# A change to a kernel

A Trainium2 kernel in raw Bass. Each change is traced through the code before it is run; then its result is given, and at the end why.

## The inputs

From the reference program:

~~~python
kernel_name = 'mk_decoder_postln_d2_seqx_r4_9d2732'
~~~

The reference program's inputs, by name, type and shape:

~~~text
x: float32 [4, 512, 256]
ctx_512: float32 [4, 1601, 128]
L0_attn_in_proj_weight: float32 [768, 256]
L0_attn_in_proj_bias: float32 [768]
L0_attn_out_proj_weight: float32 [256, 256]
L0_attn_out_proj_bias: float32 [256]
L0_xattn_Wq: float32 [256, 256]
L0_xattn_bq: float32 [256]
L0_xattn_Wk: float32 [128, 256]
L0_xattn_bk: float32 [256]
L0_xattn_Wv: float32 [128, 256]
L0_xattn_bv: float32 [256]
L0_ffn_w_router: float32 [16, 256]
L0_ffn_gate_up_proj: float32 [16, 256, 1024]
L0_ffn_down_proj: float32 [16, 512, 256]
L0_ffn_w_gate: float32 [512, 256]
L0_ffn_w_up: float32 [512, 256]
L0_ffn_w_down: float32 [256, 512]
L1_attn_wq_w: float32 [256, 256]
L1_attn_wq_b: float32 [256]
L1_attn_wk_w: float32 [256, 256]
L1_attn_wk_b: float32 [256]
L1_attn_wv_w: float32 [256, 256]
L1_attn_wv_b: float32 [256]
L1_attn_wo_w: float32 [256, 256]
L1_attn_wo_b: float32 [256]
L1_xattn_Wq: float32 [256, 256]
L1_xattn_bq: float32 [256]
L1_xattn_Wk: float32 [128, 256]
L1_xattn_bk: float32 [256]
L1_xattn_Wv: float32 [128, 256]
L1_xattn_bv: float32 [256]
L1_xattn_Wo: float32 [256, 256]
L1_xattn_bo: float32 [256]
L1_ffn_Wq: float32 [256, 256]
L1_ffn_routers: float32 [255, 256]
L1_ffn_leaf_keys: float32 [256, 256]
L1_ffn_leaf_values: float32 [256, 256]
L1_ffn_Wout_w: float32 [256, 256]
L1_ffn_Wout_b: float32 [256]
~~~

## The kernel

This version passes the check below. Parts that the changes do not touch are left out, as marked.

~~~python
from contextlib import ExitStack
import numpy as np
import concourse.bass as bass
from concourse import mybir
F32 = mybir.dt.float32
BF16 = mybir.dt.bfloat16
I32 = mybir.dt.int32
ALU = mybir.AluOpType
ACT = mybir.ActivationFunctionType
AX = mybir.AxisListType.X
P = 128
B, L, D = 4, 512, 256
N = B * L
T = N // P
TB = L // P
KD = D // P
H, HD = 16, 16
CTX, CD = 1601, 128
CT = -(-CTX // P)
E, F = 16, 512
FC = F // P
BANK = 512
EPS = 1e-5
SCALE = HD ** -0.5
G = 4
GROUPS = B * H // G
VW = 32
K_PARTS = (0, 1, 2, 0, 1, 0)
Q_PARTS = (0, 0, 0, 1, 1, 2)
QK_ROWS = HD * len(K_PARTS)
# ... lines 31 to 37 left out
class Tail:
    def __init__(self, env, c, name, banks, tiles, kc, behind=0, inputs=True):
        self.env, self.tiles, self.kc, self.banks, self.behind = env, tiles, kc, banks, behind
        self.tc = tc = len(tiles(0))
        self.ring = ring = TB // tc
        self.shared = banks[0] == banks[2]
        sb, sem = env.alloc(c)
# ... lines 45 to 62 left out
    def ps(self, which, c):
        width = 2 * BANK // self.ring
# ... lines 65 to 105 left out
    def dve_sum(self, dve, c, biased=True):
# ... lines 107 to 110 left out
        dve.tensor_tensor(self.r[:, c % self.ring, :, :], self.ps(1, c).rearrange("p (t n) -> p t n", t=self.tc),
                          self.x_chunk(c), ALU.add).then_inc(self.s_r, 1)
    def dve_stats(self, dve, c, ready=None):
# ... lines 114 to 122 left out
        dve.tensor_scalar(self.ve[:, u, :], self.mv[:, u, :, 1], EPS, None, ALU.add).then_inc(self.s_ve, 1)
# ... lines 124 to 143 left out
    def act_out(self, act, c):
# ... lines 145 to 147 left out
        width = self.tc * P
        for k in range(KD):
            last = act.activation(xT[:, k], self.ps(2, c)[:, k * width:(k + 1) * width].rearrange("p (t n) -> p t n", n=P),
                                  ACT.Copy)
        last.then_inc(self.s_xT, 1)
def slot_runs(slots):
    runs = []
    for i, j in enumerate(slots):
# ... lines 156 to 161 left out
    return runs
class Split:
    def __init__(self, env, c, name, width, bias, dst, slots, ring, rope=None, width_of=None):
        self.env, self.width, self.bias, self.dst, self.rope, self.ring = env, width, bias, dst, rope, ring
        self.width_of = width_of or (lambda n: width)
        self.slots, self.per = slots, len(slot_runs(slots(0)))
        sb, sem = env.alloc(c)
# ... lines 169 to 176 stand in the diff
        self.s_whole = sem(name + "_whole")
        self.s_hi = sem(name + "_hi")
        self.s_rest = sem(name + "_rest")
        self.s_mid = sem(name + "_mid")
        self.s_lo = sem(name + "_lo")
        self.s_out = [sem(f"{name}_out{u}") for u in range(ring)]
    def freed(self, pe, n):
        pe.wait_ge(self.s_rot if self.rope else self.s_rest, n + 1)
    def act_hi(self, act, n, ps):
        u = n % self.ring
        if n >= self.ring:
            act.wait_ge(self.s_out[u], 16 * self.per * (n // self.ring))
        if self.rope:
            act.wait_ge(self.s_whole, n + 1)
            act.activation(self.parts[:, u, 0, 0:self.width_of(n)], self.whole[:, u, :], ACT.Copy).then_inc(self.s_hi, 1)
        else:
            act.wait_ge(self.s_full, n + 1)
            act.activation(self.parts[:, u, 0, 0:self.width_of(n)], ps, ACT.Identity, bias=self.bias(n)).then_inc(self.s_hi, 1)
    def act_mid(self, act, n):
# ... lines 196 to 206 stand in the diff
        u = n % self.ring
        dve.wait_ge(self.s_hi, n + 1)
        if n >= self.ring:
            dve.wait_ge(self.s_lo, n - self.ring + 1)
        if self.rope:
            dve.tensor_tensor(self.rest[:, u, 0:self.width_of(n)], self.whole[:, u, :], self.parts[:, u, 0, 0:self.width_of(n)],
                              ALU.subtract).then_inc(self.s_rest, 1)
        else:
            dve.scalar_tensor_tensor(self.rest[:, u, 0:self.width_of(n)], ps, self.bias(n), self.parts[:, u, 0, 0:self.width_of(n)],
                                     ALU.add, ALU.subtract).then_inc(self.s_rest, 1)
    def pool_whole(self, pool, n):
        u = n % self.ring
# ... lines 219 to 225 stand in the diff
        pool.tensor_tensor(self.parts[:, u, 2, 0:self.width_of(n)], self.rest[:, u, 0:self.width_of(n)], self.parts[:, u, 1, 0:self.width_of(n)],
                           ALU.subtract).then_inc(self.s_lo, 1)
    def sp_out(self, sp, n):
        sp.wait_ge(self.s_lo, n + 1)
        dst = self.dst(n)
        for s0, slots, j, same in slot_runs(self.slots(n)):
            src = self.parts[:, n % self.ring, j:j + (1 if same else slots), 0:self.width_of(n)]
            if same:
                src = src.to_broadcast([P, slots, self.width_of(n)])
            sp.dma_start(dst[:, s0:s0 + slots, :], src).then_inc(self.s_out[n % self.ring], 16)
    def sp_end(self, sp, blocks):
        for u in range(self.ring):
            sp.wait_ge(self.s_out[u], 16 * self.per * ((blocks - u + self.ring - 1) // self.ring))
class Values:
    def __init__(self, env, c, name, items, bias, dst):
        self.env, self.items, self.bias, self.dst = env, items, bias, dst
        sb, sem = env.alloc(c)
        self.v = sb(name + "_v", [P, 2, 4, H * VW], F32)
        self.s_zero = sem(name + "_zero")
        self.s_ones = sem(name + "_ones")
        self.s_full = sem(name + "_vfull")
        self.s_read = sem(name + "_vread")
        self.s_v = sem(name + "_v")
        self.s_out = [sem(f"{name}_vout{u}") for u in range(2)]
        self.sent = [0, 0]
        self.sent_before = []
        for n, (b, kts, rows) in enumerate(items):
            self.sent_before.append(self.sent[n % 2])
            self.sent[n % 2] += 16 * len(kts)
    def pool_init(self, pool):
# ... lines 256 to 258 left out
        pool.memset(v.rearrange("p (h w) -> p h w", w=VW)[:, :, HD:HD + 1], 1.0).then_inc(self.s_ones, 1)
    def dve_copy(self, dve, n, ps):
        b, kts, rows = self.items[n]
# ... lines 262 to 265 left out
        if n >= 2:
            dve.wait_ge(self.s_out[n % 2], self.sent_before[n])
        out = self.v[0:rows, n % 2, 0:k, :].rearrange("p k (h w) -> p (k h) w", w=VW)[:, :, 0:HD]
        src = ps[0:rows, 0:k * D].rearrange("p (k n) -> p k n", k=k)
# ... lines 270 to 272 left out
        last.then_inc(self.s_v, 1)
    def act_copy(self, act, n, ps):
        b, kts, rows = self.items[n]
# ... lines 276 to 279 left out
        if n >= 2:
            act.wait_ge(self.s_out[n % 2], self.sent_before[n])
        out = self.v[0:rows, n % 2, 0:k, :].rearrange("p k (h w) -> p (k h) w", w=VW)[:, :, 0:HD]
        act.activation(out, ps[0:rows, 0:k * D].rearrange("p (h d) -> p h d", d=HD), ACT.Copy).then_inc(self.s_read, 1)
    def pool_bias(self, pool, n):
        b, kts, rows = self.items[n]
# ... lines 286 to 289 left out
        last.then_inc(self.s_v, 1)
    def sp_out(self, sp, n):
        b, kts, rows = self.items[n]
        sp.wait_ge(self.s_v, n + 1)
        for i, kt in enumerate(kts):
            sp.dma_start(self.dst[b * G:(b + 1) * G, kt * P:kt * P + rows, :].rearrange("g p n -> p g n"),
                         self.v[0:rows, n % 2, i, :].rearrange("p (g n) -> p g n", g=G)).then_inc(self.s_out[n % 2], 16)
    def sp_end(self, sp):
        for u in range(2):
            sp.wait_ge(self.s_out[u], self.sent[u])
def l0_attn(nc, env):
# ... lines 301 to 310 left out
    with ExitStack() as c_:
        sb, sem = env.alloc(c_)
# ... lines 313 to 316 left out
        val = Values(env, c_, "xv", vitems, w["x_bv"], env.vx)
# ... lines 318 to 349 left out
        with nc.Block() as block:
            @block.sync
            def _(sp):
                sp.dma_start(env.cf[:, 0:CF_FIRST], env.d["cf"][:, 0:CF_FIRST]).then_inc(s_const, 16)
                for c in range(TB):
                    for k in range(KD):
                        sp.dma_start(env.xT[:, k, :].rearrange("p (s c n) -> p s c n", s=B, c=TB)[:, :, c, :],
                                     env.d["xT"].rearrange("(k p) (s c n) -> k c p s n", p=P, s=B, c=TB)[k][c]
                                     ).then_inc(s_xT[c], 16)
                for b in range(B):
                    sp.dma_start(env.ctxT[:, b * CTX:(b + 1) * CTX], env.d["ctxT"][:, b * CTX:(b + 1) * CTX]).then_inc(s_c[b], 16)
                    if b == 0:
                        sp.dma_start(env.x[:, :, :], env.d["x"].rearrange("(t p) n -> p t n", p=P)).then_inc(s_x, 16)
                sp.dma_start(env.cf[:, CF_FIRST:CF], env.d["cf"][:, CF_FIRST:CF]).then_inc(s_wc, 16)
                for p in range(PAIRS):
                    keys.sp_out(sp, p)
                    val.sp_out(sp, p)
                keys.sp_end(sp, PAIRS)
                val.sp_end(sp)
                sp.wait_ge(s_wc, 16 * (len(env.loads["c"]) + 1))
                sp.wait_ge(s_zd, 16 * -(-ETILES // ZR))
            @block.tensor
            def _(pe):
# ... lines 373 to 393 left out
                def pair(p):
# ... lines 395 to 405 left out
                    vb, kts, rows = vitems[p]
                    pe.wait_ge(s_c[vb], 16)
                    if p >= 1:
                        pe.wait_ge(val.s_read, p)
# ... lines 410 to 413 left out
                    last.then_inc(val.s_full, 1)
# ... lines 415 to 418 left out
                pe.wait_ge(s_wa, 16 * (len(env.loads["a"]) - 2))
# ... lines 420 to 440 left out
            def _(act):
                for n, (dst, src) in enumerate(env.loads["a"]):
                    act.dma_start(dst, src).then_inc(s_wa if n >= 2 else s_w0, 16)
                for dst, src in env.loads["c"]:
                    act.dma_start(dst, src).then_inc(s_wc, 16)
# ... lines 446 to 454 left out
                def pair(p):
                    if p == 0:
                        act.wait_ge(s_wa, 16 * (len(env.loads["a"]) - 2))
# ... lines 458 to 485 left out
            def _(pool):
# ... lines 487 to 494 left out
                pool.wait_ge(s_wa, 16 * (len(env.loads["a"]) - 2))
# ... lines 496 to 508 left out
            def _(dve):
# ... lines 510 to 568 left out
                dve.scalar_tensor_tensor(bparts[:, :], brow[:, 1, :], env.ident[0:3, 2:3], brow[:, 0, :],
                                         ALU.mult, ALU.add).then_inc(s_bp, 1)
# ... lines 571 to 573 left out
def l0_xattn(nc, env):
# ... lines 575 to 579 left out
    env.logits = M_PS[:, P:P + T * E]
    NQ = B * KD
    with ExitStack() as c_:
        sb, sem = env.alloc(c_)
# ... lines 584 to 602 left out
        s_q = sem("c0_q")
# ... lines 604 to 628 left out
        with nc.Block() as block:
            @block.sync
            def _(sp):
                full = (CT - 1) * P
                for b in range(B):
                    sp.dma_start(ctx_sb[:, b, 0:CT - 1, :],
                                 env.d["ctx"][b, 0:full, :].rearrange("(k p) n -> p k n", p=P)).then_inc(s_c[b], 16)
                    sp.dma_start(ctx_sb[0:ctx_rows(CT - 1), b, CT - 1, :], env.d["ctx"][b, full:CTX, :]).then_inc(s_c[b], 16)
            @block.tensor
            def _(pe):
                def half(n):
                    b, m = divmod(n, KD)
                    if n >= 4:
                        pe.wait_ge(s_q, n - 3)
# ... lines 643 to 646 left out
                def fold(b):
                    pe.wait_ge(s_q, KD * (b + 1))
# ... lines 649 to 654 left out
                def scores(t):
                    b = t // TB
                    pe.wait_ge(s_pr, t) if t >= 1 else pe.wait_ge(s_q, NQ)
# ... lines 658 to 664 left out
                def turn(t, n):
# ... lines 666 to 674 left out
                    for kt in range(k0, k1):
                        rows = ctx_rows(kt)
# ... lines 677 to 679 left out
                def values(t):
# ... lines 681 to 687 left out
                    for n, (k0, k1) in enumerate(ROUNDS):
                        pe.wait_ge(s_pTa, 2 * t + n + 1)
                        for kt in range(k0, k1):
                            rows = ctx_rows(kt)
# ... lines 692 to 737 left out
            def _(act):
                for n in range(NQ):
                    b, m = divmod(n, KD)
                    act.wait_ge(s_qps, n + 1)
                    act.activation(qT[:, m, b * L:(b + 1) * L], bank(n % 4), ACT.Identity,
                                   bias=w["c0_bq"][:, m:m + 1]).then_inc(s_q, 1)
                def turned(t, n):
# ... lines 745 to 750 left out
                    if n == 1:
                        rows = ctx_rows(CT - 1)
# ... lines 753 to 771 left out
            def _(pool):
                for t in range(T):
                    last = pool.tensor_tensor(env.x[:, t, :], env.x[:, t, :], w["c0_bv"], ALU.add)
                last.then_inc(s_xb, 1)
                for t in range(T):
                    pool.wait_ge(s_ve, t + 1)
                    pool.tensor_tensor(rstd[:, :], ve[:, :], env.mhalf[:, 0:1], ALU.pow).then_inc(s_rstd, 1)
            @block.vector
            def _(dve):
# ... lines 781 to 791 left out
                def shift(t):
                    dve.wait_ge(s_sps, t + 1)
                    dve.tensor_reduce(mxs[:, t:t + 1], S_PS[:, 0:CTX], AX, ALU.max).then_inc(s_mx, 1)
# ... lines 795 to 797 left out
                def norm(t):
# ... lines 799 to 803 left out
                    dve.scalar_tensor_tensor(r[:, t % 2, :], O_PS[:, 0:D], rinv[:, t:t + 1], env.x[:, t, :],
                                             ALU.mult, ALU.add).then_inc(s_r, 1)
# ... lines 806 to 808 left out
                    dve.tensor_scalar(ve[:, :], mv[:, 1:2], EPS, None, ALU.add).then_inc(s_ve, 1)
# ... lines 810 to 812 left out
                for b in range(B):
                    dve.wait_ge(s_fps, b + 1)
                    dve.tensor_copy(qk[:, b * L:(b + 1) * L], bank(4 + b % 2)).then_inc(s_f, 1)
# ... lines 816 to 818 left out
                for t in range(T + 2):
                    if 1 <= t <= T:
                        turned(t - 1)
                    if t < T:
# ... lines 823 to 829 stand in the diff
        sb, sem = env.alloc(c_)
        iota, thr, iota32 = env.iota16, env.thr16, env.iota32
        tiles = lambda c: list(range(c * TB, (c + 1) * TB))
        hT = sb("hT", [P, FC, N], F32)
        slot = sb("slot", [P, T], I32)
        xs = sb("xs", [P, T, D], F32)
# ... lines 836 to 850 left out
        silu = sb("silu", [P, 2, L], F32)
        items = [(c, f) for c in range(B) for f in range(FC)]
        ROUTE_ITEMS = 9
        def shared_pe(pe, n):
            c, f = items[n]
            if n == 0:
                pe.wait_ge(s_fw, 16 * len(env.loads["f"]))
# ... lines 858 to 877 left out
        with ExitStack() as c2:
# ... lines 879 to 897 left out
            with nc.Block() as block:
                @block.sync
                def _(sp):
                    for dst, src in env.loads["1"]:
                        sp.dma_start(dst, src).then_inc(s_l1, 16)
                    sp.wait_ge(s_l1, 16 * len(env.loads["1"]))
                @block.tensor
                def _(pe):
                    for n in range(2):
                        shared_pe(pe, n)
                    pe.wait_ge(s_cnt, 1)
                    pe.matmul(PS[:, BANK:BANK + E], env.tri, pre[:, T, :], start=True, stop=True)
                    pe.matmul(PS[:, BANK + E:BANK + 2 * E], env.ones, pre[:, T, :], start=True,
                              stop=True).then_inc(s_rank, 1)
                    for n in range(2, ROUTE_ITEMS):
                        shared_pe(pe, n)
                @block.scalar
                def _(act):
                    for dst, src in env.loads["f"]:
                        act.dma_start(dst, src).then_inc(s_fw, 16)
                    act.wait_ge(s_top, 1)
                    act.activation(en[:, :], top[:, :], ACT.Exp, scale=-1.0).then_inc(s_ex, 1)
                    for n in range(ROUTE_ITEMS):
                        shared_act(act, n)
                @block.gpsimd
                def _(pool):
                    pool.wait_ge(s_slot, 1)
                    for t in range(T):
                        pool.wait_ge(s_xs, t + 1)
                        pool.indirect_dma_start(out=env.xg, out_offset=bass.IndirectOffsetOnAxis(ap=slot[:, t:t + 1], axis=0),
                                                in_=xs[:, t, :], in_offset=None).then_inc(s_scat, 16)
                    pool.wait_ge(s_scat, 16 * T)
                @block.vector
                def _(dve):
# ... lines 932 to 955 left out
                    for t in range(T):
                        dve.tensor_scalar(xs[:, t, :], env.x[:, t, :], sg[:, t:t + 1], None, ALU.mult).then_inc(s_xs, 1)
# ... lines 958 to 973 left out
                    dve.tensor_copy(slot[:, :], sf[:, :]).then_inc(s_slot, 1)
# ... lines 975 to 981 left out
        with ExitStack() as c2:
            sb2, sem2 = env.alloc(c2)
# ... lines 984 to 1006 left out
            with nc.Block() as block:
# ... lines 1008 to 1127 left out
                def _(pool):
                    def out(j, u):
                        pool.wait_ge(s_y, j + 2)
                        pool.dma_start(env.yg_t[j], yt[:, u, :]).then_inc(s_yo[u], 16)
                    with pool.Fori(0, ETILES // R) as i:
                        for u in range(R):
                            out(i * R + u, u)
                    for j in range(ETILES // R * R, ETILES):
# ... lines 1136 to 1151 stand in the diff
            b, name, m = blocks[n]
            return w["s_b" + name][:, m:m + 1], w["s_b" + name][:, 1 - m:2 - m]
        def dst(n):
            b, name, m = blocks[n]
            return (env.qs if name == "q" else env.ks).rearrange("(b p m s) l -> b m p s l", b=B, p=P, m=KD)[b][m]
        sp_ = Split(env, c_, "sqk", L, bias, dst, lambda n: Q_PARTS if blocks[n][1] == "q" else K_PARTS, 4,
                    rope=lambda n: (env.cos, env.sin_neg if blocks[n][2] == 0 else env.sin))
        val = Values(env, c_, "sv", [(b, tuple(range(TB)), P) for b in range(B)], w["s_bv"], env.vs)
        pair = lambda item: PS[:, (4 + 2 * (item % 2)) * BANK:(6 + 2 * (item % 2)) * BANK]
        item_of = lambda n: 3 * (n // 4) + n % 4 // KD
        def item_free(pe, item):
            b, what = divmod(item - 2, 3)
            if b >= 0:
                pe.wait_ge(val.s_v, b + 1) if what == 2 else sp_.freed(pe, 4 * b + KD * what + 1)
        with nc.Block() as block:
            @block.gpsimd
            def _(pool):
                def gather(c):
                    for t in PAIR_TILES(c):
                        pool.indirect_dma_start(out=xs[:, t, :], out_offset=None, in_=env.yg,
                                                in_offset=bass.IndirectOffsetOnAxis(ap=slot[:, t:t + 1], axis=0)
                                                ).then_inc(s_ga[c], 16)
                for c in range(AHEAD):
                    gather(c)
                for c in range(STEPS):
                    if c < CHUNKS:
                        tail.pool_rstd(pool, c)
                    if c + AHEAD < CHUNKS:
                        gather(c + AHEAD)
                    if c == LAG - 2:
                        val.pool_init(pool)
                    for n in blocks_at(c):
                        sp_.pool_whole(pool, n)
                    for n in blocks_at(c - 1):
                        sp_.pool_lo(pool, n)
            @block.tensor
            def _(pe):
                for c in range(STEPS):
# ... lines 1190 to 1194 left out
                    for n in blocks_at(c):
# ... lines 1196 to 1202 left out
                        last.then_inc(sp_.s_full, 1)
                        if n % 4 == 3:
# ... lines 1205 to 1210 left out
                            last.then_inc(val.s_full, 1)
            @block.scalar
            def _(act):
                for c in range(STEPS):
                    if 2 <= c < CHUNKS + 2:
                        tail.act_out(act, c - 2)
                    for n in blocks_at(c - 1):
                        sp_.act_mid(act, n)
                    for n in blocks_at(c):
                        sp_.act_hi(act, n, None)
            @block.vector
            def _(dve):
                for c in range(STEPS):
                    if c < CHUNKS:
# ... lines 1225 to 1228 left out
                        dve.tensor_tensor(tail.r[:, u, :, :], tail.r[:, u, :, :], xs[:, 2 * c:2 * c + 2, :],
                                          ALU.add).then_inc(s_all, 1)
# ... lines 1231 to 1233 left out
                    if len(blocks_at(c - 1)) and blocks_at(c - 1)[-1] % 4 == 3:
                        b = blocks_at(c - 1)[-1] // 4
                        val.dve_copy(dve, b, pair(3 * b + 2))
                    for n in blocks_at(c):
                        m = blocks[n][2]
                        ps = pair(item_of(n))
                        sp_.dve_rot(dve, n, n - m + KD, ps[:, m * L:(m + 1) * L], ps[:, (1 - m) * L:(2 - m) * L])
                    for n in blocks_at(c - 1):
# ... lines 1242 to 1257 stand in the diff
    CUTS = -(-NK // BANK)
    KU = -(-NK // CUTS)
    units = [(h, qt, e) for h in range(G) for qt in range(TB) for e in range(CUTS)]
    keys_of = lambda qt, e: (0, (qt + 1) * P) if causal else (e * KU, min((e + 1) * KU, NK))
    R1 = 4
    U = len(units)
    EARLY = U // 2 + 2 * causal
    M_STEP = (U - EARLY) * STEPS // U + 3
    S1 = STEPS + 1
    def pos(g, n):
# ... lines 1268 to 1282 stand in the diff
        mx = sb(name + "_mx", [P, COLS], F32)
# ... lines 1284 to 1291 stand in the diff
        s_1free = sem(name + "_1free")
        s_step = sem(name + "_step")
        s_mh = sem(name + "_mh")
# ... lines 1295 to 1299 left out
        ring2 = lambda n: PS[:, (4 + n % R) * BANK:(5 + n % R) * BANK]
        O_PS = PS[:, 7 * BANK:8 * BANK]
        ONE = QK_ROWS
# ... lines 1303 to 1320 stand in the diff
                        sp.dma_start(Qst[ONE + e:ONE + e + 1, u, :, :].rearrange("p h (t n) -> p (h t) n", n=P),
# ... lines 1322 to 1334 stand in the diff
                        maxima(g * S1 + (1 + M_POS), (u + 1) % R)
                        reload(g, u)
                for g in range(ROUNDS * R, GROUPS - 1):
                    maxima(g * S1 + (1 + M_POS), (g + 1) % R)
                    if g + R < GROUPS:
                        reload(g, g % R)
            @block.gpsimd
            def _(pool):
                for u in range(R):
                    pool.memset(Kst[ONE:ONE + 2, u, :, :].rearrange("p h n -> p (h n)"), 1.0).then_inc(s_ones, 1)
            @block.tensor
            def _(pe):
                def unit(g, u, n, first):
                    if n == 0:
                        pe.wait_ge(s_k[u], 16 * KLOADS * (first + 1))
                        pe.wait_ge(s_q[u], 16 * (first + 1))
                    if n >= R1 or type(g) is not int or g:
# ... lines 1352 to 1355 left out
                    last = pe.matmul(o, Qst[0:QK_ROWS, u, h, qt * P:(qt + 1) * P], Kst[0:QK_ROWS, u, h, k0:k1],
# ... lines 1357 to 1381 left out
                def values(g, u, kt, first):
                    r = rows(kt)
                    if kt == 0:
                        pe.wait_ge(s_v[u], 16 * VLOADS * (first + 1))
                        pe.wait_ge(s_ot, g + 1)
                    pe.wait_ge(s_exp, g * S1 + (2 + pos(g, kt * G + G - 1)))
# ... lines 1388 to 1429 left out
            def _(act):
# ... lines 1431 to 1433 left out
                def output(g):
                    act.wait_ge(s_pv, g * KT + (R + KT))
                    act.activation(OT[:, bass.ds(g, 1), :].rearrange("p g n -> p (g n)"), O_PS, ACT.Copy).then_inc(s_ot, 1)
# ... lines 1437 to 1457 left out
                for g in range(ROUNDS * R + 1, GROUPS):
                    group(g, g % R, True, GROUPS - 1 - g)
                output(GROUPS - 1)
            @block.vector
            def _(dve):
                def maxima(g):
                    for n in range(U):
                        dve.wait_ge(s_1, g * U + (n + 1))
                        h, qt, e = units[n]
                        k0, k1 = keys_of(qt, e)
                        dve.tensor_reduce(part[:, h * TB + qt, e:e + 1], ring1(n)[:, 0:k1 - k0], AX, ALU.max).then_inc(s_1free, 1)
                    dve.wait_ge(s_1free, g * U + U)
                    dve.tensor_reduce(mx[:, :], part[:, :, :], AX, ALU.max).then_inc(s_step, 1)
                    dve.wait_ge(s_step, g * 2 + 1)
                    dve.tensor_scalar(mh[:, 0, :], mx[:, :], -1.0, None, ALU.mult).then_inc(s_step, 1)
                    dve.wait_ge(s_step, g * 2 + 2)
                    dve.scalar_tensor_tensor(mh[:, 1, :], mx[:, :], -1.0, mh[:, 0, :], ALU.mult, ALU.subtract).then_inc(s_mh, 1)
# ... lines 1475 to 1482 stand in the diff
        sb, sem = env.alloc(c_)
        tail = Tail(env, c_, name, (2, 4, 2), PAIR_TILES, KD, behind=3)
# ... lines 1485 to 1490 stand in the diff
        s_ops = sem(name + "_ops")
        s_rc = sem(name + "_rc")
        s_cx = sem(name + "_cx")
        with nc.Block() as block:
            @block.tensor
            def _(pe):
                def by_query(t):
# ... lines 1498 to 1500 left out
                    for g in range(G):
                        last = pe.transpose(PS[:, (t % 2) * BANK + g * P:(t % 2) * BANK + (g + 1) * P],
                                            OT[:, b * G + g, i * P:(i + 1) * P], env.ident)
                    last.then_inc(s_ops, 1)
                def query_block(n):
                    b, m = divmod(n, KD)
                    pe.wait_ge(tail.s_xT, TB // 2 * (b + 1))
                    if n >= 2:
                        sp_.freed(pe, n - 2)
                    for k in range(KD):
                        last = pe.matmul(Q_PS(n), w["x_wq"][:, k, m * P:(m + 1) * P], env.xT[:, k, b * L:(b + 1) * L],
                                         start=(k == 0), stop=(k == KD - 1))
                    last.then_inc(sp_.s_full, 1)
# ... lines 1514 to 1527 left out
            def _(act):
                for c in range(STEPS):
                    for n in blocks_at(c):
                        sp_.act_hi(act, n, Q_PS(n))
                    if 3 <= c < CHUNKS + 3:
                        tail.act_out(act, c - 3)
                    if c < CHUNKS:
                        tail.act_in(act, c)
                    for n in blocks_at(c):
                        sp_.act_mid(act, n)
            @block.gpsimd
            def _(pool):
                for c in range(STEPS):
                    if c < CHUNKS:
                        tail.pool_residual(pool, c, lambda t: bo)
                    if 1 <= c <= CHUNKS:
                        tail.pool_rstd(pool, c - 1)
                    for n in blocks_at(c):
                        sp_.pool_lo(pool, n)
            @block.vector
            def _(dve):
                def context(t):
# ... lines 1550 to 1553 left out
                    dve.reciprocal(rc[:, t % 2, :], o[:, :, HD:HD + 1].rearrange("p h n -> p (h n)")).then_inc(s_rc, 1)
                    dve.wait_ge(s_rc, t + 1)
                    dve.tensor_tensor(cx[:, t % 4, :].rearrange("p (h d) -> p h d", d=HD), o[:, :, 0:HD],
                                      rc[:, t % 2, :].unsqueeze(2).to_broadcast([P, H, HD]), ALU.mult).then_inc(s_cx, 1)
                for c in range(STEPS):
# ... lines 1559 to 1564 left out
                        tail.dve_sum(dve, c - 1)
                        tail.dve_stats(dve, c - 1)
                    for n in blocks_at(c):
                        sp_.dve_rest(dve, n, Q_PS(n))
# ... lines 1569 to 1577 stand in the diff
    NG = M - 1
    DEPTH = 8
    TC = 2
    with ExitStack() as c_:
        sb, sem = env.alloc(c_)
# ... lines 1583 to 1594 left out
        s_out = sem("d_out")
        with nc.Block() as block:
            @block.tensor
            def _(pe):
                for n, (a, b_, width) in enumerate((("d_wq", "d_rT", NG), ("d_lvT", "d_woT", D))):
# ... lines 1600 to 1645 left out
            def _(pool):
                for c in range(CHUNKS):
                    tail.pool_residual(pool, c, lambda t: w["d_bout"])
                for c in range(CHUNKS):
                    tail.pool_rstd(pool, c)
            @block.vector
            def _(dve):
# ... lines 1653 to 1657 left out
                def leaves(b):
# ... lines 1659 to 1662 left out
                    for level in range(1, DEPTH):
                        n = 1 << level
                        dst = leaf[:, b % 2, :, :] if level == DEPTH - 1 else lp[:, level % 2, :, 0:2 * n]
# ... lines 1666 to 1681 left out
            def _(sp):
                for c in range(CHUNKS):
                    sp.wait_ge(tail.s_xn, c + 1)
                    sp.dma_start(env.d["out"][c * TC * P:(c + 1) * TC * P, :].rearrange("(t p) n -> p t n", p=P),
                                 env.x[:, c * TC:(c + 1) * TC, :]).then_inc(s_out, 16)
                sp.wait_ge(s_out, 16 * CHUNKS)
CF = 5 * P + 2 * E + ETILES + 3 * L
CF_FIRST = 5 * P + 2 * E + ETILES
MATS = {
    "a0_in": (D, 3 * D, "a"), "a0_out": (D, D, "a"), "x_wk": (CD, D, "a"), "x_wv": (CD, D, "a"),
    "c0_wq": (D, D, "c"), "c0_wkT": (D, CD, "c"), "c0_wv": (CD, D, "c"), "f_router": (D, E, "c"),
# ... lines 1693 to 1701 stand in the diff
    env.d = d
    with ExitStack() as ctx:
        layer_sems = []
        def alloc(c):
            def sb(name, shape, dt):
                return c.enter_context(nc.sbuf_tensor(name, shape, dt))
            def sem(name, keep=False):
                handle = nc.alloc_semaphore(name)
                if not keep:
# ... lines 1711 to 1717 stand in the diff
        env.qx = scratch("qx", (B * H * QK_ROWS, L), BF16)
        env.vx = scratch("vx", (GROUPS, CTX, G * VW), F32)
        env.ks = scratch("ks", (B * H * QK_ROWS, L), BF16)
        env.qs = scratch("qs", (B * H * QK_ROWS, L), BF16)
        env.vs = scratch("vs", (GROUPS, L, G * VW), F32)
        env.xg = scratch("xg", (ETILES * P, D), F32)
        env.yg = scratch("yg", (ETILES * P, D), F32)
        env.xg_t = env.xg.rearrange("(j p) n -> j p n", p=P)
        env.yg_t = env.yg.rearrange("(j p) n -> j p n", p=P)
        env.gu_t, env.dn_t = d["f_gu"], d["f_dn"]
        psum = ctx.enter_context(nc.psum_tensor("psum", [P, 8 * BANK], F32))
        env.PS = psum[:, :]
        env.x = sb("x_sb", [P, T, D], F32)
        env.xT = sb("xT_sb", [P, KD, N], F32)
        env.cf = sb("cf_sb", [P, CF], F32)
        env.cb = sb("cb_sb", [P, 3 * P], BF16)
        mh = sb("mhalf", [P, TB], F32)
        env.mhalf = mh[:, :]
        at = 0
        parts = []
        for n in (P, P, P, P, P, E, E, ETILES, L, L, L):
            parts.append(env.cf[:, at:at + n])
# ... lines 1740 to 1746 stand in the diff
                if l == layer:
                    if k == P:
                        t = sbw(name + "_sb", [P, n], F32)
                        env.w[name] = t[:, :]
                        env.loads[layer].append((t[:, :], d[name]))
                    else:
                        t = sbw(name + "_sb", [P, k // P, n], F32)
                        env.w[name] = t
                        env.loads[layer].append((t[:, :, :], d[name].rearrange("(k p) n -> p k n", p=P)))
            if layer == "a":
                t = sbw("a0_bin_sb", [3, 3 * D], F32)
                env.w["a0_bin"] = t[:, :]
                env.loads[layer].insert(1, (t[:, :], d["a0_bin"].partition_broadcast(3)))
            for name, l in ROWS.items():
                if l == layer:
                    t = sbw(name + "_sb", [P, D], F32)
                    env.w[name] = t[:, :]
                    env.loads[layer].append((t[:, :], d[name].partition_broadcast(P)))
            for name, l in COLS.items():
                if l == layer:
                    t = sbw(name + "_sb", [P, KD], F32)
                    env.w[name] = t[:, :]
                    env.loads[layer].append((t[:, :], d[name]))
        with ExitStack() as c0:
            sbc, _ = alloc(c0)
            ctxT_sb = sbc("ctxT_sb", [CD, B * CTX], F32)
            env.ctxT = ctxT_sb
            weights("c", c0)
            with ExitStack() as c1:
                weights("a", c1)
# ... lines 1777 to 1801 stand in the diff
    f = np.zeros((P, CF), np.float32)
    i = np.arange(P)
    at = 0
# ... lines 1805 to 1808 left out
    put(np.eye(P, dtype=np.float32))
# ... lines 1810 to 1817 left out
    frac = (2 * np.arange(HD // 2) / HD).astype(np.float32)
    scale = np.power(np.float32(2500), frac).astype(np.float32)
    angle = np.arange(L).astype(np.float32)[None, :] / scale[:, None]
# ... lines 1821 to 1858 left out
~~~

## The check

Each version is built for the chip and then run in the instruction-level simulator with its race detector on. The run must end, and the outputs must be finite and agree with the reference within bounds. A version can fail by a data race, a semaphore race, a deadlock, NaN or inf, wrong values, a read of memory that it has not written, or a refusal by the build. The simulator fills memory that was never written with NaN and refuses most reads of bytes that still belong to an earlier tile. The race detector takes semaphore waits and drains, with what follows from them, as order. Queue order serves between TensorE's matmuls and transposes, except in the row-tile case below; on another engine it does not order a compute instruction's write after an earlier compute instruction's read, whatever the distance. It also counts as data races, when nothing orders them, two engines on one PSUM bank and 32-partition quadrant, reads included; two matmuls from different row tiles of one tiling mode into one bank and quadrant; and two Pool instructions in which different Q7 cores both read or both write the same 16 partitions, the cores being counted from each operand's start partition. A wait on an engine's compute instruction covers its earlier compute instructions. Most reads of SBUF or PSUM bytes last written under another tensor's name are refused, padding included.

## Change 1, to the kernel above

~~~diff
--- before.py
+++ after.py
@@ -169,8 +169,8 @@
         self.parts = sb(name + "_parts", [P, ring, 3, width], BF16)
         self.rest = sb(name + "_rest", [P, ring, width], F32)
         if rope:
-            self.ta = sb(name + "_ta", [P, ring, width], F32)
-            self.tb = sb(name + "_tb", [P, ring, width], F32)
+            self.ta = sb(name + "_ta", [P, 2, width], F32)
+            self.tb = sb(name + "_tb", [P, 2, width], F32)
             self.whole = sb(name + "_whole", [P, ring, width], F32)
         self.s_full = sem(name + "_full")
         self.s_rot = sem(name + "_rot")
@@ -196,11 +196,11 @@
         act.wait_ge(self.s_rest, n + 1)
         act.activation(self.parts[:, n % self.ring, 1, 0:self.width_of(n)], self.rest[:, n % self.ring, 0:self.width_of(n)], ACT.Copy).then_inc(self.s_mid, 1)
     def dve_rot(self, dve, n, full, ps_a, ps_b):
-        u = n % self.ring
+        u = n % 2
         ba, bb = self.bias(n)
         dve.wait_ge(self.s_full, full)
-        if n >= self.ring:
-            dve.wait_ge(self.s_whole, n - self.ring + 1)
+        if n >= 2:
+            dve.wait_ge(self.s_whole, n - 1)
         dve.scalar_tensor_tensor(self.ta[:, u, :], ps_a, ba, self.rope(n)[0], ALU.add, ALU.mult)
         dve.scalar_tensor_tensor(self.tb[:, u, :], ps_b, bb, self.rope(n)[1], ALU.add, ALU.mult).then_inc(self.s_rot, 1)
     def dve_rest(self, dve, n, ps=None):
@@ -219,7 +219,7 @@
         pool.wait_ge(self.s_rot, n + 1)
         if n >= self.ring:
             pool.wait_ge(self.s_rest, n - self.ring + 1)
-        pool.tensor_tensor(self.whole[:, u, :], self.ta[:, u, :], self.tb[:, u, :], ALU.add).then_inc(self.s_whole, 1)
+        pool.tensor_tensor(self.whole[:, u, :], self.ta[:, n % 2, :], self.tb[:, n % 2, :], ALU.add).then_inc(self.s_whole, 1)
     def pool_lo(self, pool, n):
         u = n % self.ring
         pool.wait_ge(self.s_mid, n + 1)
@@ -823,7 +823,7 @@
                         shift(t)
                     if t >= 2:
                         norm(t - 2)
-def l0_ffn(nc, env):
+def l0_ffn(nc, env, hb):
     w, PS = env.w, env.PS
     R = 3
     with ExitStack() as c_:
@@ -1136,16 +1136,19 @@
                         out(j, j % R)
                     for u in range(R):
                         pool.wait_ge(s_yo[u], 16 * ((ETILES - u + R - 1) // R))
-        combine_and_prepare(nc, env, hT, xs, slot)
-def combine_and_prepare(nc, env, hT, xs, slot):
+        env.next_layer()
+        return combine_and_prepare(nc, env, hT, xs, slot, hb)
+def combine_and_prepare(nc, env, hT, xs, slot, hb):
     w, PS = env.w, env.PS
     LAG, AHEAD = 4, 3
+    FIRST_LOAD = 12
     blocks = [(b, name, m) for b in range(B) for name in ("q", "k") for m in range(KD)]
     STEPS = LAG + len(blocks) // KD + 1
     blocks_at = lambda c: range((c - LAG) * KD, (c - LAG + 1) * KD) if 0 <= (c - LAG) * KD < len(blocks) else ()
     with ExitStack() as c_:
         _, sem = env.alloc(c_)
         tail = Tail(env, c_, "t2", (0, 0, 2), PAIR_TILES, FC, inputs=False)
+        hb.semaphores(sem, "sa")
         s_all = sem("f_all")
         s_ga = [sem(f"f_ga{c}", keep=True) for c in range(CHUNKS)]
         def bias(n):
@@ -1242,16 +1245,48 @@
                         sp_.dve_rest(dve, n)
             @block.sync
             def _(sp):
+                def load(g):
+                    hb.load_q(sp, g, g)
+                    hb.load_k(sp, g, g)
                 for n in range(len(blocks)):
+                    if n == FIRST_LOAD:
+                        sp_.sp_end(sp, 4)
+                        sp.wait_ge(val.s_out[0], val.sent_before[2])
+                        load(0)
                     sp_.sp_out(sp, n)
                     if n % 4 == 3:
                         val.sp_out(sp, n // 4)
-                sp_.sp_end(sp, len(blocks))
-                val.sp_end(sp)
-def heads_loop(nc, env, name, NK, causal, qp, kp, vp, OT):
+                for g in range(1, hb.RING):
+                    load(g)
+    def stored(sp):
+        sp_.sp_end(sp, len(blocks))
+        val.sp_end(sp)
+    return stored
+class HeadBuffers:
+    RING = 3
+    def __init__(self, env, c, name, NK, causal, qp, kp, vp, Q=None):
+        self.NK, self.causal, self.qp, self.kp, self.vp = NK, causal, qp, kp, vp
+        self.KLOADS = 1 if causal else len(K_PARTS)
+        sb, _ = env.alloc(c)
+        R = self.RING
+        self.K = sb(name + "_K", [P, R, G, NK], BF16)
+        self.Q = Q if Q is not None else sb(name + "_Q", [P, R, G, L], BF16)
+    def semaphores(self, sem, name):
+        self.s_k = [sem(f"{name}_k{u}") for u in range(self.RING)]
+        self.s_q = [sem(f"{name}_q{u}") for u in range(self.RING)]
+    def load_q(self, sp, g, u):
+        sp.dma_start(self.Q[0:QK_ROWS, u, :, :], self.qp(g)).then_inc(self.s_q[u], 16)
+    def load_k(self, sp, g, u):
+        if self.causal:
+            sp.dma_start(self.K[0:QK_ROWS, u, :, :], self.kp(g)).then_inc(self.s_k[u], 16)
+        else:
+            for j, part in enumerate(K_PARTS):
+                sp.dma_start(self.K[j:QK_ROWS:len(K_PARTS), u, :, :], self.kp(g, part)).then_inc(self.s_k[u], 16)
+def heads_loop(nc, env, name, hb, stored, OT):
     PS = env.PS
+    NK, causal, R = hb.NK, hb.causal, hb.RING
+    Kst, Qst, s_k, s_q, KLOADS = hb.K, hb.Q, hb.s_k, hb.s_q, hb.KLOADS
     KT = -(-NK // P)
-    R = 3
     STEPS = KT * G
     rows = lambda kt: min(P, NK - kt * P)
     q0 = lambda kt: kt * P if causal else 0
@@ -1268,15 +1303,12 @@
         return n + (n > M_STEP and not (type(g) is int and g == GROUPS - 1))
     M_POS = M_STEP + 1
     COLS = G * TB
-    KLOADS = 1 if causal else len(K_PARTS)
+    VLOADS = 1 if NK % P == 0 else 2
     LEAD = 8
-    VLOADS = 1 if NK % P == 0 else 2
     ROUNDS = (GROUPS - R - 1) // R
     assert U % R1 == 0 and GROUPS == R * ROUNDS + R + 1
     with ExitStack() as c:
         sb, sem = env.alloc(c)
-        Kst = sb(name + "_K", [P, R, G, NK], BF16)
-        Qst = sb(name + "_Q", [P, R, G, L], BF16)
         Vg = sb(name + "_V", [P, R, KT, G * VW], F32)
         Pr = sb(name + "_P", [P, R, G, L], F32)
         part = sb(name + "_part", [P, COLS, CUTS], F32)
@@ -1284,8 +1316,6 @@
         mh = sb(name + "_mh", [P, 2, COLS], BF16)
         mrow = sb(name + "_mrow", [2 * COLS, P], BF16)
         s_ones = sem(name + "_ones")
-        s_k = [sem(f"{name}_k{u}") for u in range(R)]
-        s_q = [sem(f"{name}_q{u}") for u in range(R)]
         s_v = [sem(f"{name}_v{u}") for u in range(R)]
         s_mq = [sem(f"{name}_mq{u}") for u in range(R)]
         s_1 = sem(name + "_1")
@@ -1303,18 +1333,12 @@
         with nc.Block() as block:
             @block.sync
             def _(sp):
-                def load_kq(g, u):
-                    sp.dma_start(Qst[0:QK_ROWS, u, :, :], qp(g)).then_inc(s_q[u], 16)
-                    if causal:
-                        sp.dma_start(Kst[0:QK_ROWS, u, :, :], kp(g)).then_inc(s_k[u], 16)
-                    else:
-                        for j, part in enumerate(K_PARTS):
-                            sp.dma_start(Kst[j:QK_ROWS:len(K_PARTS), u, :, :], kp(g, part)).then_inc(s_k[u], 16)
                 def load_v(g, u):
                     full = NK // P
-                    sp.dma_start(Vg[:, u, 0:full, :], vp[g][0:full * P, :].rearrange("(k p) n -> p k n", p=P)).then_inc(s_v[u], 16)
+                    sp.dma_start(Vg[:, u, 0:full, :],
+                                 hb.vp[g][0:full * P, :].rearrange("(k p) n -> p k n", p=P)).then_inc(s_v[u], 16)
                     if full < KT:
-                        sp.dma_start(Vg[0:rows(full), u, full, :], vp[g][full * P:NK, :]).then_inc(s_v[u], 16)
+                        sp.dma_start(Vg[0:rows(full), u, full, :], hb.vp[g][full * P:NK, :]).then_inc(s_v[u], 16)
                 def maxima(items_before, u):
                     sp.wait_ge(s_exp, items_before + 1)
                     for e in range(2):
@@ -1322,13 +1346,14 @@
                                      mrow[e * COLS:(e + 1) * COLS, :]).then_inc(s_mq[u], 16)
                 def reload(g, u):
                     sp.wait_ge(s_2, g * S1 + (1 + S1))
-                    load_kq(g + R, u)
+                    hb.load_q(sp, g + R, u)
+                    hb.load_k(sp, g + R, u)
                     sp.wait_ge(s_pv, g * KT + (R + KT))
                     load_v(g + R, u)
                 for g in range(R):
-                    load_kq(g, g)
                     load_v(g, g)
                 maxima(0, 0)
+                stored(sp)
                 with sp.Fori(0, ROUNDS) as i:
                     for u in range(R):
                         g = i * R + u
@@ -1475,8 +1500,9 @@
                 maxima(0)
                 with dve.Fori(1, GROUPS) as g:
                     maxima(g)
-def heads_tail(nc, env, name, OT, wo, bo, queries=False):
+def heads_tail(nc, env, name, OT, wo, bo, hb=None):
     w, PS = env.w, env.PS
+    queries = hb is not None
     STEPS = CHUNKS + (4 if queries else 3)
     blocks_at = lambda c: range((c - 5) // 2 * KD, (c - 3) // 2 * KD) if queries and c >= 5 and c % 2 else ()
     with ExitStack() as c_:
@@ -1485,6 +1511,8 @@
         if queries:
             sp_ = Split(env, c_, "xq", L, lambda n: w["x_bq"][:, n % KD:n % KD + 1],
                         lambda n: env.qx.rearrange("(n p s) l -> n p s l", p=P, s=len(Q_PARTS))[n], lambda n: Q_PARTS, 4)
+            hb.semaphores(sem, "xa")
+            s_wd = sem("l1_wd")
         Q_PS = lambda n: PS[:, (6 + n % 2) * BANK:(7 + n % 2) * BANK]
         rc = sb(name + "_rc", [P, 2, H], F32)
         cx = sb(name + "_cx", [P, 4, D], F32)
@@ -1569,9 +1597,20 @@
             if queries:
                 @block.sync
                 def _(sp):
+                    for g in range(hb.RING):
+                        hb.load_k(sp, g, g)
                     for n in range(B * KD):
+                        if n == 2 * KD:
+                            sp_.sp_end(sp, KD)
+                            for g in range(hb.RING):
+                                hb.load_q(sp, g, g)
                         sp_.sp_out(sp, n)
-                    sp_.sp_end(sp, B * KD)
+                    for dst, src in env.loads["d"]:
+                        sp.dma_start(dst, src).then_inc(s_wd, 16)
+    def stored(sp):
+        sp_.sp_end(sp, B * KD)
+        sp.wait_ge(s_wd, 16 * len(env.loads["d"]))
+    return stored
 def l1_tree(nc, env):
     w, PS = env.w, env.PS
     M = D
@@ -1693,9 +1732,9 @@
     "f_wg": (D, F, "f"), "f_wu": (D, F, "f"), "f_wd": (F, D, "f"),
     "s_wq": (D, D, "1"), "s_wk": (D, D, "1"), "s_wv": (D, D, "1"), "s_wo": (D, D, "1"),
     "x_wq": (D, D, "1"), "x_wo": (D, D, "1"),
-    "d_wq": (D, D, "1"), "d_rT": (D, D - 1, "1"), "d_lvT": (D, D, "1"), "d_woT": (D, D, "1"),
+    "d_wq": (D, D, "d"), "d_rT": (D, D - 1, "d"), "d_lvT": (D, D, "d"), "d_woT": (D, D, "d"),
 }
-ROWS = {"a0_bout": "a", "x_bv": "a", "c0_bv": "c", "s_bv": "1", "s_bo": "1", "x_bo": "1", "d_bout": "1"}
+ROWS = {"a0_bout": "a", "x_bv": "a", "c0_bv": "c", "s_bv": "1", "s_bo": "1", "x_bo": "1", "d_bout": "d"}
 COLS = {"x_bk": "a", "c0_bq": "c", "c0_bk": "c", "s_bq": "1", "s_bk": "1", "x_bq": "1"}
 def build(nc, d):
     env = Env()
@@ -1711,7 +1750,16 @@
                     layer_sems.append(handle)
                 return handle
             return sb, sem
-        env.alloc = alloc
+        def next_layer():
+            with nc.Block() as block:
+                @block.sync
+                def _(sp):
+                    for handle in layer_sems:
+                        sp.sem_clear(handle)
+            for handle in layer_sems:
+                nc.release_semaphore(handle)
+            layer_sems.clear()
+        env.alloc, env.next_layer = alloc, next_layer
         sb, sem = alloc(ctx)
         scratch = lambda name, shape, dt: nc.dram_tensor(name, shape, dt, kind="Internal").ap()
         env.kx = scratch("kx", (B * D, 3, CTX), BF16)
@@ -1740,7 +1788,7 @@
             at += n
         env.ident, _, _, env.tri, env.ones, env.iota16, env.thr16, env.iota32, env.cos, env.sin, env.sin_neg = parts
         env.identb, env.mask_q, env.mask_k = (env.cb[:, i * P:(i + 1) * P] for i in range(3))
-        env.w, env.loads = {}, {"a": [], "c": [], "f": [], "1": []}
+        env.w, env.loads = {}, {"a": [], "c": [], "f": [], "1": [], "d": []}
         def weights(layer, c):
             sbw, _ = alloc(c)
             for name, (k, n, l) in MATS.items():
@@ -1777,25 +1825,21 @@
                 l0_attn(nc, env)
             l0_xattn(nc, env)
         weights("1", ctx)
+        stacks = lambda a: lambda g: a.rearrange("(g h r) n -> g r h n", g=GROUPS, r=QK_ROWS)[g]
+        kx_part = lambda g, j: env.kx.rearrange("(g h d) j n -> j g d h n", g=GROUPS, d=HD)[j][g]
+        sa = HeadBuffers(env, ctx, "sa", L, True, stacks(env.qs), stacks(env.ks), env.vs)
         with ExitStack() as c0:
             weights("f", c0)
-            l0_ffn(nc, env)
-        with nc.Block() as block:
-            @block.sync
-            def _(sp):
-                for handle in layer_sems:
-                    sp.sem_clear(handle)
-        for handle in layer_sems:
-            nc.release_semaphore(handle)
-        layer_sems.clear()
-        stacks = lambda a: lambda g: a.rearrange("(g h r) n -> g r h n", g=GROUPS, r=QK_ROWS)[g]
-        kx_part = lambda g, j: env.kx.rearrange("(g h d) j n -> j g d h n", g=GROUPS, d=HD)[j][g]
+            stored = l0_ffn(nc, env, sa)
+        weights("d", ctx)
         with ExitStack() as c1:
-            sbc, _ = alloc(c1)
-            OT = sbc("OT", [P, GROUPS, L], F32)
-            heads_loop(nc, env, "sa", L, True, stacks(env.qs), stacks(env.ks), env.vs, OT)
-            heads_tail(nc, env, "t3", OT, env.w["s_wo"], env.w["s_bo"], queries=True)
-            heads_loop(nc, env, "xa", CTX, False, stacks(env.qx), kx_part, env.vx, OT)
+            sb1, _ = alloc(c1)
+            OT = sb1("OT", [P, GROUPS, L], F32)
+            heads_loop(nc, env, "sa", sa, stored, OT)
+            with ExitStack() as c2:
+                xa = HeadBuffers(env, c2, "xa", CTX, False, stacks(env.qx), kx_part, env.vx, Q=sa.Q)
+                stored = heads_tail(nc, env, "t3", OT, env.w["s_wo"], env.w["s_bo"], xa)
+                heads_loop(nc, env, "xa", xa, stored, OT)
             heads_tail(nc, env, "t4", OT, env.w["x_wo"], env.w["x_bo"])
         l1_tree(nc, env)
 def constants():
~~~

### Trace

1. The hunks in order.
 - `Split`: `ta`/`tb` shrink from `ring` slots to 2; `dve_rot` and `pool_whole` index `n % 2`, and the wait becomes `s_whole >= n - 1`.
 - `l0_ffn`: takes `hb`, calls `env.next_layer()` before `combine_and_prepare`, and returns its `stored`.
 - `combine_and_prepare`: allocates the `sa_k`/`sa_q` semaphores, loads group 0 at n = 12 and groups 1 and 2 after the stores. The final `sp_end` pair moves into `stored`.
 - `HeadBuffers`: owns K and Q; `xa` reuses `sa.Q`.
 - `heads_loop`: no first K/Q loads. It issues `load_v`, `maxima(0, 0)`, then `stored(sp)`.
 - `heads_tail`: loads xa K, xa Q and the "d" weights; the final wait moves into `stored`.
 - `build`: new weight layer "d", clears moved earlier, new allocation order.

2. Can the two-slot `ta`/`tb` be overwritten early? Block n writes slot n % 2, last used by n-2. `s_whole >= n - 1` means Pool has finished blocks 0..n-2. n = 0 and 1 do not wait; n = 2 waits for 1; n = 15 waits for 14. Pool reads after `s_rot >= n + 1`. The line closes the hazard.

3. Can it deadlock? At step c, DVE's rot needs the whole of step c-1's blocks. Pool does that at step c-1, behind `pool_lo` of blocks two steps earlier than that, whose rest DVE issued at step c-2. No cycle.

4. Is the earlier clear safe? The printed expert block ends with Pool waiting on `s_yo[u]` for every store, and the clear stands in a Block of its own. Combine's printed semaphores are allocated after it. The waits of lines 1008 to 1127 are left out, so only the printed part is settled.

5. Does `load(0)` at n = 12 read finished rows? `sp_end(sp, 4)` waits `16 * per` on each of four semaphores, with per = 3 for both `Q_PARTS` and `K_PARTS`. Later blocks on slot u are issued only after `act_hi` saw the previous one complete, so 48 means blocks 0..3. Groups 0..3 are batch 0, whose four blocks are 0..3. `sent_before[2]` = 64 is value item 0, which fills `vs` groups 0..3. So the K/Q loads for groups 0..2 and the later `load_v` of 0..2 read landed rows.

6. xa Q: `sp_end(sp, KD)` at n = 4 waits 48 on u = 0 and 1, and 0 on u = 2 and 3. Blocks 0 and 1 are batch 0, groups 0..3, so loading groups 0..2 is sound. `kx` comes from layer 0. Rows 96 and 97 of K and Q still come from the memset and `maxima`. The "d" weights are awaited in `stored`, before the tree.

7. Space in the xa loop, in bytes per partition.
 - x 16384, xT 16384, cf about 8956 (with ETILES near 31), cb and mhalf 784.
 - "1" weights 12288 + 3072 + 24; "d" 9208.
 - sa K and Q 24576; OT 32768; xa K 3·4·1601·2 = 38424.
 - Subtotal about 162868.
 - Vg 3·13·128·4 = 19968; Pr 24576; part, mx, mh and mrow about 640.
 - Total about 208052, against about 208 KiB. It fits by about 4.9 KB.

8. The removed waits: what did `sp_end` protect besides DRAM rows? The stores read `self.parts` in SBUF. `parts` belongs to `c_` of `heads_tail`, freed on return. `stored` now runs in the next `heads_loop`, after new tensors have been placed. Which `t3` stores are open when the block ends? `act_hi` for n = 4..7 waits for n - 4, so stores 0..3 are done. Stores 4..7, reading all four slots of `parts`, have no wait until `stored`. A Block's end orders engines, but it is no wait for the landing of these SP stores: the Trainium skill's DMA page says nothing orders DMAs across the 16 engines, and the author's ordering is the completion semaphore.

9. Where do the next tensors land? In `t3` the free area starts at about 162868: Tail (size T, left out), then `parts` 12288, `rest` 8192, rc 128, cx 4096. For that to fit, T is at most about 25.4 KB. `parts` therefore starts between 162868 and about 188300. In the xa loop, Vg covers 162868..182836 and Pr slot 0 covers 182836..191028. Whatever T is, `parts` begins inside one of these. With the visible Tail pieces (r 2·2·256·4 = 4096 and an input tile of similar size), it begins near 171 KB, inside Vg slots 1 and 2.

10. Are those writes held back? SP's sequence is: stores 4..7, loads of "d", end of Block, then `for g in range(R): load_v(g, g)`, then `maxima(0, 0)`, and only then `stored(sp)`. The `load_v` DMAs wait on nothing. They write bytes that stores 4..7 may still be reading. If T pushed `parts` into Pr slot 0, ACT's group 0 exponentials would write there; they need `s_mq[0]` from `maxima(0, 0)`, which also precedes `stored`. Neither case is ordered. Could the same SP queue order the two DMAs? The skill states that completion is not FIFO per issuing engine, so no.

11. Is the first loop equally exposed? In combine, `parts` of `sqk` starts at about 148068 plus left-out tiles plus Tail. The sa loop puts Vg at 124444..130588 and Pr up to about 155164, with part, mx, mh and mrow just after. An overlap with the tail end of Pr or with `part` is possible but depends on lines 836 to 850. As to `stored`, `part` is written by DVE before it. This stays open, and would be an earlier fault of the same kind.

12. Weighing: rope slots, DRAM ordering and the space count hold. The deferred `stored` leaves SBUF sources free while their stores are open, and the xa Vg loads write onto them with no wait on any schedule. The sa loop may meet the same fault earlier. The forecast is a data race in SBUF between outstanding `parts` stores and the next loop's first writes.

Verdict before the run: it fails with a data race (chance of passing: 14 in 100).

### Result

The version failed with a data race.

~~~text
RaceCondition: Single-core race (core 0)
WRITE(sa_part) without proper synchronization with prior op READ(sqk_parts) that updates sqk_out0 to 192, but this WRITE only waited on sqk_out0 >= 144. The prior op is SDMA packets on HWDGE queue of SP (qSPDynamicHW) engines 0,1,2,3,4,5,6,7,8,9,10,11,12,13,14,15 (#248 on engine 0).
Prior Instruction I-4684 :  SP DMACopy out=[dt.bfloat16@qs_set+2361856:[[6144, 128], [1, 512]]] in=[dt.bfloat16@sqk_parts_set+1024:[[6144, 128], [1, 512]]] queue=qSPDynamicHW mode=Copy oob_is_err=True cce_op=AluOpType.bypass single_packet=False ant_dge_precooked=True  update:S[sqk_out0]+=16
Current Instruction I-6428 : DVE TensorReduce wait:S[sa_1]>=1 out=[dt.float32@sa_part_set:[[16, 128], [1, 1]]] in=[dt.float32@psum_set:[[4096, 128], [1, 128]]] op=AluOpType.max axis=AxisListType.X  update:S[sa_1free]++1
~~~

## Trying a fix

Steps 8 and 11 found this: the `sqk_out0` increment to 192 is block 12's third store, slot 0. DVE's `sa_part` write has only 144, from that block's `act_hi`. A repair must await stores before their Block ends; `t3`, found in steps 9 and 10, needs it too.

~~~diff
--- before.py
+++ after.py
@@ -1259,8 +1259,6 @@
                 for g in range(1, hb.RING):
                     load(g)
-    def stored(sp):
-        sp_.sp_end(sp, len(blocks))
-        val.sp_end(sp)
-    return stored
+                sp_.sp_end(sp, len(blocks))
+                val.sp_end(sp)
 class HeadBuffers:
     RING = 3
@@ -1354,5 +1352,6 @@
                     load_v(g, g)
                 maxima(0, 0)
-                stored(sp)
+                if stored is not None:
+                    stored(sp)
                 with sp.Fori(0, ROUNDS) as i:
                     for u in range(R):
@@ -1608,6 +1607,6 @@
                     for dst, src in env.loads["d"]:
                         sp.dma_start(dst, src).then_inc(s_wd, 16)
+                    sp_.sp_end(sp, B * KD)
     def stored(sp):
-        sp_.sp_end(sp, B * KD)
         sp.wait_ge(s_wd, 16 * len(env.loads["d"]))
     return stored
~~~

Each Block now ends after every store from `parts` and `v` has landed, so the next loop may reuse those bytes and read the stored rows. The early K/Q loads and the deferred wait for the "d" weights stay; their destinations outlive the Block. No tensor or semaphore is added. The main risks are a fault hidden behind the first, such as the zero-count waits in `sp_end(sp, KD)`, and the left-out lines. A pass is likely. Chance of passing: 83 in 100.

The patched version passed the check.

The pass confirms that the reported race is gone; the patched version was not run on a chip. It cures the fault with real completion waits, which also cover `val.v`, and gives up the overlap of the last stores with the next loop's start. The `t3` hunk was not tested alone. "A repair must await stores before their Block ends" is too strong: a wait before the first conflicting write, or disjoint bytes, would also do.

## Why change 1 failed

The rule, from the Trainium skill's DMA page: a DMA is known to have finished, its read of the source included, once its full semaphore count has arrived. Between such a read and a DVE write, the checker takes as order only waits and drains, with what follows from them. Before the change, `sp_.sp_end(sp, len(blocks))` and `val.sp_end(sp)` closed combine's Block behind the stores.

On a chip the overwrite could put maxima into the `qs` rows if the store is slow; nothing orders the two. Not run.

The trace in hindsight. The forecast of a data race was right. Step 8 decided it: `stored` lets stores outlive the SBUF they read. Its leading pair was another, the t3 stores against the xa `load_v`; the reported pair stood in step 11 as an open possibility, resting on left-out lines 836 to 850. The result settles it: they overlap, and "`part` is written by DVE before it" holds. Step 10's answer about the SP queue does not hold as argued: within one ring, that is one queue of one DMA engine, a later packet's write comes after an earlier packet's read, and for such a pair on the SP queue only packets on different engines are unordered. Whether the `load_v` writes race with the t3 stores therefore depends on how their packets are spread, and so "Neither case is ordered" and step 12's claim about the xa Vg loads are not proved. The same holds for the try's "needs it too". No run reached the t3 code unmended; the patched version waits inside that Block too. The left-out waits of step 4 and Tail's size in step 9 stay unprinted.

To carry over. When a final wait on output DMAs is moved past the scope that owns their SBUF source, list what the next scope places on those bytes and check that each write there either is ordered after the reads of the open stores or misses their sources.
